# A change to a kernel

A Trainium2 kernel in raw Bass for eight cores. Each change is traced through the code before it is run; then its result is given, and at the end why.

## The inputs

From the reference program:

~~~python
kernel_name = 'mk_vit_tower_cls_d2_tok_img768_r4_a4e19a'
~~~

The reference program's inputs, by name, type and shape, before any split over the cores:

~~~text
x: float32 [16, 3, 128, 128]
cls_tok: float32 [1, 1, 192]
L0_tok_ln1_g: float32 [768]
L0_tok_ln1_b: float32 [768]
L0_tok_W: float32 [768, 192]
L0_tok_b: float32 [192]
L0_tok_ln2_g: float32 [192]
L0_tok_ln2_b: float32 [192]
L0_attn_Wq: float32 [192, 192]
L0_attn_Wk: float32 [192, 192]
L0_attn_Wv: float32 [192, 192]
L0_attn_Wo: float32 [192, 192]
L0_ffn_attn_q: float32 [4, 192, 768]
L0_ffn_attn_k: float32 [4, 192, 768]
L0_ffn_attn_v: float32 [4, 192, 768]
L0_ffn_attn_o: float32 [4, 768, 192]
L0_ffn_ffn_wi: float32 [4, 192, 768]
L0_ffn_ffn_wo: float32 [4, 768, 192]
L0_ffn_ln1: float32 [4, 192]
L0_ffn_ln2: float32 [4, 192]
L0_ffn_ln_f: float32 [192]
L0_ffn_rel_emb: float32 [32, 12]
L0_ffn_gate_w: float32 [2, 192, 8]
L0_ffn_moe_w1: float32 [2, 8, 192, 768]
L0_ffn_moe_w2: float32 [2, 8, 768, 192]
L1_attn_sc_token: float32 [1, 196, 192]
L1_attn_W_qkv: float32 [192, 576]
L1_attn_W_proj: float32 [192, 192]
L1_attn_b_proj: float32 [192]
L1_ffn_w_fc_sh: float32 [192, 192]
L1_ffn_w_proj_sh: float32 [192, 192]
L1_ffn_w1: float32 [8, 192, 192]
L1_ffn_w2: float32 [8, 192, 192]
L1_ffn_router_w: float32 [8, 192]
L1_ffn_balance_bias: float32 [8]
~~~

## The kernel

This version passes the check below. Parts that the changes do not touch are left out, as marked.

~~~python
import numpy as np
import concourse.bass as bass
from concourse import mybir
from contextlib import ExitStack
F32 = mybir.dt.float32
U32 = mybir.dt.uint32
ALU = mybir.AluOpType
ACT = mybir.ActivationFunctionType
AX = mybir.AxisListType
CORES = 8
ALL_IMAGES, SIDE, PATCH, COLORS = 16, 8, 16, 3
IMAGES = ALL_IMAGES // CORES
NP = SIDE * SIDE
N = NP + 1
T = IMAGES * N
D, D0, D1 = 192, 128, 64
PIX = PATCH * PATCH * COLORS
PJ = PIX // 128
HEADS, DH, DK = 12, 16, 64
HP = 32
HG = 128 // HP
NG = HEADS // HG
F, FC = 768, 6
FH = FC // 2
HB = HEADS // 2
# ... lines 26 to 32 left out
NBUCKETS, MAX_DISTANCE = 32, 128
BK = 128 // NBUCKETS
# ... lines 35 to 72 left out
def bucket_one_hot():
# ... lines 74 to 76 left out
    scale = np.float32(np.log(MAX_DISTANCE / exact))
# ... lines 78 to 82 left out
def constants():
    p = np.arange(128)
    ident = p[:, None] == p[None, :]
# ... lines 86 to 94 left out
class Count:
    def __init__(self, sem, per, start=0):
        self.sem, self.per, self.start = sem, per, start
    def at(self, step, n):
        return self.start + step * self.per + n
def wait(eng, c, step, n):
    if c.at(step, n) > 0:
        eng.wait_ge(c.sem, c.at(step, n))
def vit_tower(nc, a, out):
    ctx = ExitStack()
    with ctx:
# ... lines 106 to 109 left out
        def count(name, per=1, start=0):
            return Count(sem(name), per, start)
# ... lines 112 to 114 left out
        ident, halves, causal = cst[:, 0:128], cst[:, 128:256], cst[0:N, 256:256 + N]
        sel = sb("sel", [128, (E + E // 2) * 128])
        bw = sb("bw", [BK * NBUCKETS, 2 * N - 1 + BK * HEADS])
# ... lines 118 to 124 left out
        ug = sb("ug", [128, 2, T])
# ... lines 126 to 128 left out
        rstd = sb("rstd", [128, T])
        half_y = sb("half_y", [128, T])
        y_scaled = sb("y_scaled", [128, 2, T])
        rcol = sb("rcol", [N, IMAGES])
        bias = sb("bias", [N, HEADS, N])
        qT = sb("qT", [128, FC, T])
        kz = sb("kz", [128, FC, IMAGES, 2 * N])
        v = sb("v", [128, IMAGES, F])
        big = sb("big", [128, 9408])
        mx = sb("mx", [N, IMAGES, HEADS])
        sm = sb("sm", [N, IMAGES, HEADS])
# ... lines 140 to 158 left out
        def part(p, *shape):
# ... lines 160 to 166 left out
        P = part(N, 2, IMAGES, HB * N)
        PT = part(128, 2, IMAGES, HB * N)
        cT = part(128, FC, T)
        cR = part(128, 4, FH * N)
        hid = part(128, 4, FC, T)
        cwb = part(128, E, T)
        cut[0] = 0
        X = part(128, PIX)
        Xn = part(128, PIX)
        Xt = part(128, PJ, 128)
        yn = part(128, D0 + 2 * D1)
        cut[0] = 0
        aP = part(N, IMAGES, NG, HG * N)
        aR = part(128, IMAGES, NG * N)
        ayT = part(128, NG, T)
        q3 = part(128, NG * T)
        cut[0] = 0
        bP = part(N, IMAGES, HEADS, KT * SCH)
        bPT = part(SCH, 2, KT, 2 * N)
        kcat = part(128, NG, IMAGES, KEYS)
        cut[0] = 0
        r2 = part(128, E // 2 + 1, 3, T)
        rc = part(128, E // 2, 3, T)
        qz = kz.rearrange("p (g x) i n -> p g (x i n)", g=NG)[:, :, 0:IMAGES * HG * N].rearrange("p g (i n) -> p g i n", i=IMAGES)
        kT = kz.rearrange("p f i n -> p (f i n)")[:, 0:FC * T].rearrange("p (f t) -> p f t", f=FC)
        k3 = qT[:, 0:NG, :]
        yT = qT[:, NG:2 * NG, :]
        bR = qT[:, 0:NG, :]
        pick = ug_next[:, 0, 0:128]
        vz = v[:, :, 0:HEADS * HP].rearrange("p i (h d) -> p i h d", h=HEADS)
        vp = vz[0:N]
        vsp = v[0:SCH, :, HEADS * HP:2 * HEADS * HP].rearrange("p j (h d) -> p j h d", h=HEADS)
        bank = ctx.enter_context(nc.psum_tensor("bank", [128, 8, 512], F32))
# ... lines 200 to 214 left out
        t_var, t_rs = count("t_var"), count("t_rs")
# ... lines 216 to 224 left out
        l_mean = count("l_mean")
        l_xc = count("l_xc", 2)
        l_sq = count("l_sq", 2)
        l_var = count("l_var")
        l_rs = count("l_rs")
        l_done = count("l_done")
# ... lines 231 to 240 left out
        y_half, y_copy, y_0, y_1 = (count(f"y_{x}") for x in ("half", "copy", "0", "1"))
        n_u = count("n_u", 4)
        n_ug = count("n_ug", 4)
        n_sq = count("n_sq", 4, -2)
        n_ms = count("n_ms", 3, -1)
        n_rs = count("n_rs", 2)
        n_rc = count("n_rc")
        n_next = count("n_next", 4)
# ... lines 249 to 256 stand in the diff
        pt_full, pt_ev = count("pt_full", 4), count("pt_ev", 4)
        c_full, c_inv, c_ev = count("c_full", 4), count("c_inv", 4), count("c_ev", 4)
        f_up = count("f_up", 2)
        f_ev0, f_ev1 = count("f_ev0"), count("f_ev1")
        f_dn = count("f_dn")
        g_log, g_sub, g_exp, g_cw, g_cwt, g_cws = (count(f"g_{x}") for x in ("log", "sub", "exp", "cw", "cwt", "cws"))
        g_bc, g_bev = count("g_bc", 3), count("g_bev", 3)
        e_up, e_act = count("e_up", 2 * E), count("e_act", 2 * E)
        e_muld, e_mulp = count("e_muld", E), count("e_mulp", E)
        e_dn = count("e_dn", E - 1)
# ... lines 267 to 283 left out
        r_bc, r_mul = sem("r_bc"), sem("r_mul")
        r_rs, r_shared = sem("r_rs"), sem("r_shared")
        r_res = sem("r_res")
        v_step, a_step = sem("v_step"), sem("a_step")
        def over(x, n):
            return x.unsqueeze(1).broadcast_to([x.shape[0], n, x.shape[1]])
        def chunks(x, n):
            return x[:, 0:n * T].rearrange("p (j t) -> p j t", j=n)
# ... lines 292 to 298 stand in the diff
        SPREAD_BANKS = (6, 7, 2, 3)
        HIDDEN = [((p, k), (p + 1, k), (p + k, 2)) for p in range(0, E // 2, 2) for k in range(2)]
        GROUPS = [(i, g) for i in range(IMAGES) for g in range(NG)]
        def last_use(k):
            name = LOADS[k]
            if name == "tok":
                return t_y, 1
            if name == "a_qv":
# ... lines 307 to 309 left out
            if name == "a_o":
                return y_1.sem, y_1.at(OUTS["a"], 1)
            if name[0] == "o":
                y = y_1 if name[1] == "c" else y_0
                return y.sem, y.at(OUTS["o" + name[-1]], 1)
            if name[:2] == "wc":
                return y_1.sem, y_1.at(OUTS[f"f{name[-1]}"], 1)
            if name[:2] == "wf":
                layer = int(name[2])
                if layer in MOE_LAYERS:
                    return f_dn.sem, f_dn.at(MOE_LAYERS.index(layer), 1)
                return y_0.sem, y_0.at(OUTS[f"f{layer}"], 1)
            if name[0] == "w" and name[2] == "_":
                m, e = MOE_LAYERS.index(int(name[3])), int(name[5])
                if name[1] == "1":
                    return e_up.sem, e_up.at(m, 2 * e + 2)
                if e == E - 1 and m == 0:
                    return y_half.sem, y_half.at(HALVED[f"f{name[3]}"], 1)
                if e == E - 1:
                    return y_0.sem, y_0.at(OUTS[f"f{name[3]}"], 1)
                return e_dn.sem, e_dn.at(m, e + 1)
            c = {"q": q_full, "k": k_full, "v": v_full, "wi": f_up}[name[:-1]]
            return c.sem, c.at(int(name[-1]), c.per)
# ... lines 333 to 336 left out
        def heads_of(u):
            i, g, k = PAIRS[u]
            return [(g * HG + x, slice(x * HP, (x + 1) * HP)) for x in (k, k + 2)]
# ... lines 340 to 345 left out
        def _(sp):
# ... lines 347 to 354 left out
            def sources(name, slot):
# ... lines 356 to 360 left out
                if name == "a_o":
                    first = w[:, 0:D].rearrange("(g r) c -> r g c", g=2)
                    parts = []
                    for x in range(HG):
                        r, dst = slice(x * DH, (x + 1) * DH), slot[x * HP:x * HP + DH, 0:NG * 2 * D0]
# ... lines 366 to 395 left out
            for k, name in enumerate(LOADS):
# ... lines 397 to 400 left out
                if k == 0:
                    sp.dma_start(bw[:, :], a["buckets"]).then_inc(s_bw, 16)
# ... lines 403 to 415 left out
        def loaded(eng, name):
            k = LOAD[name]
            eng.wait_ge(s_w[k % RING], ARRIVED[name])
            return ring[:, k % RING, :]
        @block.gpsimd
        def _(pool):
# ... lines 422 to 441 left out
            pool.tensor_scalar(router, router, -1.0, None, ALU.mult).then_inc(c_cls, 1)
            pool.wait_ge(c_cls, 5)
            def times_gain(gain, layer):
                for c in range(2):
                    pool.tensor_scalar(ug_next[:, c, :], uT[:, c, :], vecs(gain, 2 * layer + c), None,
                                       ALU.mult).then_inc(n_next.sem, 1)
            for layer in range(LAYERS):
# ... lines 449 to 457 left out
                def by_head(u, x, op):
                    h, i = UNITS[u]
                    p = P[:, h, i, :].rearrange("p (h k) -> p h k", h=HB)
                    return pool.tensor_tensor(p, p, x[:, i, h * HB:(h + 1) * HB].unsqueeze(2).broadcast_to([N, HB, N]), op)
# ... lines 462 to 470 left out
                if layer in MOE_LAYERS:
                    m = MOE_LAYERS.index(layer)
                    for e in range(E):
                        wait(pool, g_bev, m, e // 3 + 1)
                        wait(pool, e_act, m, 2 * e + 2)
                        x = hid[:, slot(e), FH:FC, :]
                        pool.tensor_tensor(x, x, over(cwb[:, e, :], FH), ALU.mult).then_inc(e_mulp.sem, 1)
# ... lines 478 to 481 left out
            pool.memset(v[:, :, 0:2 * HEADS * HP].rearrange("p i (h d) -> p i h d", d=HP)[:, :, :, DH:DH + 1], 1.0).then_inc(c_mem, 1)
            wait(pool, y_0, OUTS[f"f{LAYERS - 1}"], 1)
            pool.memset(bP[:, :, :, KEYS:], 0.0)
            pool.tensor_copy(pick.rearrange("p (x c) -> p x c", x=HG), ident[:, DH::HP].unsqueeze(2).broadcast_to([128, HG, HP])).then_inc(c_mem, 1)
            for k in range(2):
# ... lines 487 to 490 left out
                pool.tensor_tensor(y, y, bR[:, g0:g1, i * N:(i + 1) * N], ALU.mult).then_inc(b_nrm, 1)
            pool.wait_ge(r_sqr, 1)
            pool.wait_ge(r_rs, 1)
            pool.tensor_tensor(r2[:, 0, 0:2, :], r2[:, 0, 0:2, :], over(rstd[:, :], 2), ALU.mult).then_inc(r_shared, 1)
        @block.scalar
        def _(act):
            act.dma_start(X[:, 0:PIX // 2], a["patches"][:, 0:PIX // 2]).then_inc(s_x[0], 16)
            steps = [0]
            def power_of(dst, src, power, bias, scale, signal):
                steps[0] += 1
                act.activation(dst, src, ACT.Ln, bias=bias, scale=scale).then_inc(a_step, 1)
                act.wait_ge(a_step, steps[0])
                act.activation(dst, dst, ACT.Exp, scale=power).then_inc(signal, 1)
            def inverse_root(dst, src, eps, signal, scale=1.0):
                power_of(dst, src, -0.5, eps[:, :], scale, signal.sem)
# ... lines 506 to 513 left out
            for j in range(3):
                act.activation(Xt[:, j, :], bank[:, 0, j * 128:(j + 1) * 128], ACT.Identity,
                               scale=vecs("ln1_g", j), bias=vecs("ln1_b", j)).then_inc(t_xa, 1)
# ... lines 517 to 519 left out
            act.activation(hT[:, 0, :].rearrange("p (i n) -> p i n", n=N)[:, :, 1:N],
                           bank[:, 3, 0:128].rearrange("p (i n) -> p i n", n=NP), ACT.Identity,
                           scale=vecs("ln2_g"), bias=vecs("ln2_b")).then_inc(t_ha, 1)
            for s in range(2):
                act.wait_ge(t_bias, s + 1)
                k0, k1 = BSPLIT[s] * BK, min(N, BSPLIT[s + 1] * BK)
                act.activation(bias[:, :, k0:k1], bank[0:N, s, 0:(k1 - k0) * HEADS].rearrange("p (k h) -> p h k", h=HEADS),
                               ACT.Copy).then_inc(t_bev, 1)
            def column_root(layer, eps, scale=1.0):
                wait(act, n_ms, layer, 2)
                inverse_root(rcol[:, :], bank[0:N, 5, 0:IMAGES], eps[0:N], n_rc, scale=scale)
            def ln_block(k):
# ... lines 532 to 535 left out
                if k == 1:
                    inverse_root(rstd[:, :], bank[:, 7, 0:T], eps56, n_rs, scale=1.0 + EPS6)
                    column_root(0, eps56, scale=1.0 + EPS6)
                inverse_root(ln_rstd[:, :], bank[:, 7, 0:T], eps5, l_rs)
            def own_blocks(heads, src, signal):
                for h in heads:
                    r = slice(h * HP, (h + 1) * HP)
                    act.activation(qz[r, :, :, h * N:(h + 1) * N],
                                   src[r, 0:NG * T].rearrange("p (g i n) -> p g i n", g=NG, i=IMAGES),
                                   ACT.Copy).then_inc(signal, 1)
            ln_block(0)
            act.wait_ge(c_mem, 1)
            for i in range(IMAGES):
                act.wait_ge(a_s, i + 1)
                act.activation(aP[:, i].rearrange("p g (x q) -> p x g q", x=HG),
                               bank[0:N, A_SCORES[i]:A_SCORES[i] + HG, 0:NG * N].rearrange("p x (g q) -> p x g q", g=NG), ACT.Square,
                               scale=DH ** -0.5, bias=ones[0:N, 0:1]).then_inc(a_sqr, 1)
# ... lines 553 to 563 left out
            def t5_root(layer, which):
                wait(act, n_ms, layer, 1 + 2 * which)
                inverse_root(rstd[:, :], bank[:, 6 if which else 7, 0:T], eps6, n_rs)
                if not which and layer < LAYERS:
                    column_root(layer, eps6)
            def exp(layer, u):
                h, i = UNITS[u]
                wait(act, p_sub, layer, u + 1)
                act.activation(P[:, h, i, :], P[:, h, i, :], ACT.Exp).then_inc(p_exp.sem, 1)
            for layer in range(LAYERS):
                if layer:
                    t5_norm(layer, 0)
                else:
                    act.wait_ge(c_mem, 4)
                for h in range(2):
                    wait(act, q_full, layer, h + 1)
                    act.activation(qT[:, h * FH:(h + 1) * FH, :], chunks(bank[:, h], FH), ACT.Copy).then_inc(q_ev.sem, 1)
                def values(u):
# ... lines 582 to 598 stand in the diff
                    t5_squares(layer, 1)
                    wait(act, f_up, layer, 1)
                    act.activation(hid[:, 0, 0:FH, :], chunks(bank[:, 4], FH), ACT.Relu).then_inc(f_ev0.sem, 1)
                    t5_root(layer, 1)
                else:
                    t5_norm(layer, 1)
                    m = MOE_LAYERS.index(layer)
                    wait(act, g_sub, m, 1)
                    act.activation(gw[:, :, 1:2], gw[:, :, 0:1], ACT.Exp).then_inc(g_exp.sem, 1)
                    ready(ACT.Gelu)
                    def spread_weights(k):
                        n = min(3, E - 3 * k)
                        wait(act, g_bc, m, k + 1)
                        act.activation(cwb[:, 3 * k:3 * k + n, :], chunks(bank[:, 6 + k % 2], n), ACT.Copy).then_inc(g_bev.sem, 1)
                    for e in range(E):
                        for s in range(2):
# ... lines 615 to 619 left out
                            act.activation(hid[:, slot(e), s * FH:(s + 1) * FH, :],
                                           chunks(bank[:, (0, 4)[e % 2] + s], FH), ACT.Gelu).then_inc(e_act.sem, 1)
# ... lines 622 to 626 left out
            for g in range(NG):
                act.wait_ge(b_sc, 1)
                for i in range(IMAGES):
                    act.activation(kcat[:, g, i, 0:SC], bank[:, g, 0:SC], ACT.Copy).then_inc(b_sca, 1)
# ... lines 631 to 634 left out
            act.activation(rq[:, :], bank[0:N, 3, 0:IMAGES], ACT.Copy, scale=DH ** -0.5).then_inc(b_rq, 1)
            act.wait_ge(b_rq, 1)
            def exps(u):
                i, s = u // HB, 2 * (u % HB)
                act.wait_ge(b_mx, u + 1)
                for k in range(2):
                    last = act.activation(bP[:, i, s + k, 0:KEYS], bank[0:N, 2 * (u % AHEAD) + k, 0:KEYS], ACT.Exp,
                                          scale=rq[:, i:i + 1] if undivided(u) else 1.0, bias=mx[:, i, s + k:s + k + 1])
# ... lines 643 to 648 left out
            for u in range(0, BU, 2):
# ... lines 650 to 653 left out
                act.activation(bPT[:, 0].rearrange("p t n -> p (t n)"), bank[0:SCH, transposed_bank(u), 0:KT * 2 * N],
                               ACT.Copy).then_inc(b_pa, 1)
# ... lines 656 to 663 left out
            power_of(rcol[:, :], bank[0:N, 5, 2 * IMAGES * E:2 * IMAGES * E + IMAGES], -0.5, eps5[0:N], 1.0, r_col)
            act.wait_ge(r_col, 1)
            for i in range(IMAGES):
                act.activation(lg[:, i, :], bank[0:N, 5, i * E:(i + 1) * E], ACT.Exp, scale=rcol[:, i:i + 1]).then_inc(r_exp, 1)
            wait(act, l_var, 3, 1)
            power_of(rstd[:, :], bank[:, 7, 0:T], -1.0, eps5[:, :], 1.0, r_rs)
            for p in range(E // 2 + 1):
                act.wait_ge(r_up, p + 1)
                n = 3 if p else 2
                act.activation(r2[:, p, 0:n, :], chunks(bank[:, p], n), ACT.Relu).then_inc(r_rel, 1)
# ... lines 674 to 676 left out
        def _(dve):
            steps = [0]
            def step(ins):
# ... lines 680 to 684 left out
            halves_of_x = [slice(h * PIX // 2, (h + 1) * PIX // 2) for h in range(2)]
# ... lines 686 to 688 left out
            step(last)
            dve.bn_aggr(out=mv[:, :], in_=st[:, :, :].rearrange("p s c -> p (s c)")).then_inc(t_var.sem, 1)
            wait(dve, t_rs, 0, 1)
            for h in range(2):
                dve.tensor_scalar(Xn[:, halves_of_x[h]], X[:, halves_of_x[h]], mv[:, 0:1], rs[:, :],
                                  ALU.subtract, ALU.mult).then_inc(t_xn, 1)
            dve.wait_ge(s_vec, NVECS)
            dve.wait_ge(t_tr, 2)
            for j in range(3, PJ):
                dve.tensor_scalar(Xt[:, j, :], bank[:, 1, (j - 3) * 128:(j - 2) * 128], vecs("ln1_g", j), vecs("ln1_b", j),
                                  ALU.mult, ALU.add).then_inc(t_xd, 1)
            dve.wait_ge(t_y, 1)
            yt = bank[:, 2, 0:D]
            step(dve.bn_stats(out=st[:, 0, :], in_=yt))
            dve.bn_aggr(out=mv[:, :], in_=st[:, 0, :]).then_inc(t_var.sem, 1)
            wait(dve, t_rs, 1, 1)
            for c0, c1, n in ((0, 0, D), (D, D0, D1)):
                dve.tensor_scalar(yn[:, c0:c0 + n], yt[:, c1:c1 + n], mv[:, 0:1], rs[:, :],
                                  ALU.subtract, ALU.mult).then_inc(t_yn, 1)
            dve.wait_ge(t_yt, 1)
            dve.tensor_scalar(hT[:, 1, :].rearrange("p (i n) -> p i n", n=N)[:, :, 1:N],
                              bank[:, 4, 0:128].rearrange("p (i n) -> p i n", n=NP), vecs("ln2_g", 1), vecs("ln2_b", 1),
                              ALU.mult, ALU.add).then_inc(t_hd, 1)
            def divided(layer):
                wait(dve, n_rs, layer, 2)
                wait(dve, n_ug, layer, 4)
                for c in range(2):
                    dve.tensor_tensor(xn[:, c, :], ug[:, c, :], rstd[:, :], ALU.mult).then_inc(g_xn.sem, 1)
            def ln_block(k, meanwhile=None):
# ... lines 718 to 722 left out
                if k == 1:
                    wait(dve, l_xc, k, 2)
                    for c in range(2):
                        dve.tensor_scalar(ug[:, c, :], xc[:, c, :], vecs("t5_ln1", c), None, ALU.mult).then_inc(n_ug.sem, 1)
                wait(dve, l_rs, k, 1)
                dve.tensor_tensor(uT[:, :, :], xc[:, :, :], over(ln_rstd[:, :], 2), ALU.mult).then_inc(l_done.sem, 1)
# ... lines 729 to 735 left out
            dve.tensor_tensor(k3, chunks(bank[:, 1], NG), over(ln_rstd[:, :], NG), ALU.mult).then_inc(a_kd, 1)
            dve.wait_ge(a_q, 1)
            dve.tensor_tensor(q3.rearrange("p (g t) -> p g t", g=NG), chunks(bank[:, 0], NG), over(ln_rstd[:, :], NG),
                              ALU.mult).then_inc(a_qr, 1)
            dve.wait_ge(a_v, 1)
            dve.wait_ge(c_mem, 3)
            dve.tensor_copy(vp[:, :, :, 0:DH], bank[0:N, 2, 0:IMAGES * D].rearrange("p (i h d) -> p i h d", i=IMAGES, h=HEADS)
                            ).then_inc(a_vd, 1)
            for i in range(IMAGES):
                dve.wait_ge(a_sqr, i + 1)
                p = aP[:, i].rearrange("p g (x q) -> p (g x) q", x=HG)
                dve.scalar_tensor_tensor(p, p, 1.0, over(causal, HEADS), ALU.add, ALU.mult).then_inc(a_p, 1)
            for i in range(IMAGES):
                dve.wait_ge(a_y, i + 1)
                dve.wait_ge(a_r, i + 1)
                dve.tensor_tensor(ayT[:, :, i * N:(i + 1) * N], bank[:, A_Y[i], 0:NG * N].rearrange("p (g q) -> p g q", g=NG),
                                  aR[:, i, :].rearrange("p (g q) -> p g q", g=NG), ALU.mult).then_inc(a_yd, 1)
# ... lines 753 to 757 left out
            def residual(layer, which, c, src):
                n = 2 * which + c + 1
                if which and layer not in MOE_LAYERS:
                    wait(dve, n_rs, layer, 2)
                    step(dve.tensor_tensor(y_scaled[:, c, :], src, rstd[:, :], ALU.mult))
# ... lines 763 to 767 left out
                    wait(dve, n_next, layer, n)
                if c:
                    add()
                if more:
                    gain = vecs("t5_ln1", 2 * (layer + 1) + c) if which else vecs("t5_ln2", 2 * layer + c)
                    dve.scalar_tensor_tensor(ug[:, c, :], src, gain, ug_next[:, c, :], ALU.mult, ALU.add).then_inc(n_ug.sem, 1)
                if not c:
                    add()
# ... lines 776 to 783 stand in the diff
                wait(dve, p_add, layer, u + 1)
                dve.tensor_reduce(mx[:, i, h * HB:(h + 1) * HB], P[:, h, i, :].rearrange("p (h k) -> p h k", h=HB), AX.X, ALU.max,
                                  negate=True).then_inc(p_max.sem, 1)
            def best_two(src, found=None):
                for i in range(IMAGES):
                    last = dve.max(top[:, i, :], src[:, i, :])
                step(last)
                if found:
# ... lines 792 to 794 left out
                step(last)
                step(dve.tensor_copy(idf[:, :, :], idx[:, :, :]))
            def one_hot(i, place, then, op, dst):
                if place:
                    return dve.tensor_scalar(dst[:, i, :], iot[:, i, :], idf[:, i, 1:2], then, ALU.is_equal, op)
                return dve.scalar_tensor_tensor(dst[:, i, :], iot[:, i, :], idf[:, i, 0:1], then, ALU.is_equal, op)
            dve.wait_ge(t_bev, 2)
            for layer in range(LAYERS):
                wait(dve, n_rs, layer, 1)
                if layer == 0:
                    dve.wait_ge(c_mem, 4)
                for h in range(2):
                    wait(dve, k_full, layer, h + 1)
                    dve.tensor_tensor(kT[:, h * FH:(h + 1) * FH, :], chunks(bank[:, 2 + h], FH), over(rstd[:, :], FH),
                                      ALU.mult).then_inc(k_ev.sem, 1)
                wait(dve, n_rc, layer, 1)
# ... lines 811 to 836 stand in the diff
                    residual(layer, 0, c, bank[:, c, 0:T])
                moe = layer in MOE_LAYERS
                if moe:
                    m = MOE_LAYERS.index(layer)
                    divided(layer)
                    wait(dve, n_rs, layer, 2)
                    for s, f_ev in enumerate((f_ev0, f_ev1)):
                        wait(dve, f_up, layer, s + 1)
                        dve.scalar_tensor_tensor(hid[:, DENSE, s * FH:(s + 1) * FH, :], chunks(bank[:, 4 + s], FH), 0.0,
                                                 over(rstd[:, :], FH), ALU.max, ALU.mult).then_inc(f_ev.sem, 1)
                else:
                    wait(dve, f_up, layer, 2)
                    dve.tensor_scalar(hid[:, 0, FH:FC, :], chunks(bank[:, 5], FH), 0.0, None, ALU.max).then_inc(f_ev1.sem, 1)
                if moe:
# ... lines 851 to 857 left out
                    for i in range(IMAGES):
                        last = one_hot(i, 1, gw[:, i, 1:2], ALU.mult, m2)
                    step(last)
# ... lines 861 to 863 left out
                    step(last)
                    dve.tensor_tensor(cw, m1[:, :, :], gw[:, :, 2:3].broadcast_to([N, IMAGES, E]), ALU.mult).then_inc(g_cw.sem, 1)
                    wait(dve, g_cwt, m, 1)
                    dve.tensor_copy(cwT[0:E, :], bank[0:E, 6, 256:256 + T]).then_inc(g_cws.sem, 1)
                    for e in range(E):
                        wait(dve, g_bev, m, e // 3 + 1)
                        wait(dve, e_act, m, 2 * e + 1)
                        x = hid[:, slot(e), 0:FH, :]
                        dve.tensor_tensor(x, x, over(cwb[:, e, :], FH), ALU.mult).then_inc(e_muld.sem, 1)
# ... lines 873 to 880 left out
            step(dve.tensor_tensor(xn[:, :, :], uT[:, :, :], over(rstd[:, :], 2), ALU.mult))
            for c in range(2):
                dve.scalar_tensor_tensor(hT[:, c, :], xn[:, c, :], vecs("ln_f", c), hT[:, c, :], ALU.mult, ALU.add).then_inc(f_res, 1)
            dve.wait_ge(c_mem, 7)
            dve.wait_ge(f_res, 2)
            def shared_values():
                dve.wait_ge(b_sc, 2)
                dve.tensor_copy(vsp[:, :, :, 0:DH], bank[0:SCH, 5, 0:2 * D].rearrange("p (j h d) -> p j h d", j=2, h=HEADS)
# ... lines 889 to 894 left out
            dve.tensor_tensor(kcat[:, :, :, SC:KEYS], bank[:, 4, 0:NG * T].rearrange("p (g i n) -> p g i n", g=NG, i=IMAGES),
                              by_token(slice(0, 128)), ALU.mult).then_inc(b_kd, 1)
            dve.wait_ge(b_qkv, 2)
            for h in (1, 3):
                r = slice(h * HP, (h + 1) * HP)
                dve.scalar_tensor_tensor(qz[r, :, :, h * N:(h + 1) * N],
                                         bank[r, 6, 0:NG * T].rearrange("p (g i n) -> p g i n", g=NG, i=IMAGES), DH ** -0.5,
                                         by_token(slice(h * HP, (h + 1) * HP)), ALU.mult, ALU.mult).then_inc(b_qd, 1)
            def largest(u):
                i, s = u // HB, 2 * (u % HB)
                dve.wait_ge(b_s, u + 1)
                b0 = 2 * (u % AHEAD)
                m = mx[:, i, s:s + 2]
                last = dve.tensor_reduce(m, bank[0:N, b0:b0 + 2, 0:KEYS], AX.X, ALU.max, negate=True)
                if undivided(u):
                    step(last)
                    dve.wait_ge(b_rq, 1)
                    last = dve.tensor_scalar(m, m, rq[:, i:i + 1], None, ALU.mult)
                last.then_inc(b_mx, 1)
            def raw(k):
                dve.wait_ge(b_y, (HB, 2 * HB - 2)[k])
                dve.tensor_copy(*context(*NORMED[k])).then_inc(b_raw, 1)
            for u in range(AHEAD):
                largest(u)
            dve.wait_ge(b_qkv, 4)
            dve.tensor_copy(vp[:, :, :, 0:DH], bank[0:N, 7, 0:IMAGES * D].rearrange("p (i h d) -> p i h d", i=IMAGES, h=HEADS)
                            ).then_inc(b_vd, 1)
            for u in range(BU):
                if u + AHEAD < BU and not u % 2:
                    largest(u + AHEAD)
                if u % 2:
# ... lines 926 to 929 left out
                    if u + AHEAD < BU:
                        largest(u + AHEAD)
                if u == HB:
# ... lines 933 to 937 left out
            dve.tensor_tensor(y, x, bR[:, g0:g1, i * N:(i + 1) * N], ALU.mult).then_inc(b_end, 1)
# ... lines 939 to 947 left out
            step(dve.tensor_scalar(lg[:, :, :], lg[:, :, :], 1.0, None, ALU.add))
            step(dve.reciprocal(lg[:, :, :], lg[:, :, :]))
            step(dve.tensor_tensor(cw, lg[:, :, :], over(vecs("balance", 0, E)[0:N], IMAGES), ALU.add))
            best_two(cw)
            for place, m in enumerate((m1, m2)):
                for i in range(IMAGES):
                    last = dve.scalar_tensor_tensor(m[:, i, :], iot[:, i, :], idf[:, i, place:place + 1], lg[:, i, :],
                                                    ALU.is_equal, ALU.mult)
            step(last)
            step(dve.tensor_tensor(m1[:, :, :], m1[:, :, :], m2[:, :, :], ALU.add))
            step(dve.reduce_sum(gw[:, :, 0], m1[:, :, :], AX.X))
            step(dve.tensor_scalar(gw[:, :, 0:1], gw[:, :, 0:1], 1e-20, None, ALU.add))
            step(dve.reciprocal(gw[:, :, 1:2], gw[:, :, 0:1]))
            dve.tensor_tensor(cw_by_tile, m1[:, :, :].unsqueeze(2).broadcast_to([N, IMAGES, HG, E]),
                              gw[:, :, 1:2].unsqueeze(2).broadcast_to([N, IMAGES, HG, E]), ALU.mult).then_inc(r_cw, 1)
            dve.wait_ge(r_rs, 1)
            dve.wait_ge(r_cwt, 1)
            dve.tensor_tensor(cwT[:, :], bank[:, 5, 256:256 + T], rstd[:, :], ALU.mult).then_inc(r_cws, 1)
            for p in range(E // 2):
                dve.wait_ge(r_sqr, p + 2)
                dve.wait_ge(r_bc, p + 1)
                spread = chunks(bank[:, SPREAD_BANKS[p]], 3)
                for a, b in ((0, 1), (1, 3)) if p == 0 else ((0, 3),):
                    dve.tensor_tensor(rc[:, p, a:b], r2[:, p + 1, a:b], spread[:, a:b], ALU.mult).then_inc(r_mul, 1)
# ... lines 972 to 976 left out
        def _(pe):
            def mm(dst, lhs, rhs, start, stop):
                return pe.matmul(dst, lhs, rhs, start=start, stop=stop)
# ... lines 980 to 982 left out
            def chunk1(b, terms, start=True, stop=True, at=0):
                for j, (w, x) in enumerate(terms):
                    half = (at + j) % 2
                    r = slice(half * D1, (half + 1) * D1)
# ... lines 987 to 995 left out
            def whole(b, w, x, at, n):
                for j in range(at, at + n):
                    last = mm(bank[:, b, 0:T], w[:, j * 128:(j + 1) * 128], x[:, j, :], j == 0, j == FC - 1)
                return last
            def back(name, b, w, x, n):
                for c, y in enumerate((y_0, y_1)):
                    for k in range(n):
                        at = (2 * k + c) * D0
                        last = mm(bank[:, b + c, 0:T], w[:, at:at + D0], x[:, k, :], k == 0, k == n - 1)
# ... lines 1005 to 1010 left out
            def column_moments(layer):
                for i in range(IMAGES):
                    n, dst = slice(i * N, (i + 1) * N), bank[0:N, 5, i:i + 1]
# ... lines 1014 to 1022 left out
            for s in range(2):
                pe.wait_ge(t_xn, s + 1)
                for c in range(3):
                    j = 3 * s + c
                    last = pe.transpose(bank[:, s, c * 128:(c + 1) * 128], Xn[:, j * 128:(j + 1) * 128], ident)
                last.then_inc(t_tr, 1)
            w = loaded(pe, "tok")
            mm(bank[:, 2, 0:D], ident, vecs("tok_b", 0, D), True, False)
            for j in range(PJ):
                if j < 3:
                    pe.wait_ge(t_xa, j + 1)
                else:
                    pe.wait_ge(t_xd, j - 2)
                last = mm(bank[:, 2, 0:D], Xt[:, j, :], w[:, j * D:(j + 1) * D], False, j == PJ - 1)
            last.then_inc(t_y, 1)
            pe.wait_ge(s_bw, 16)
            for s in range(2):
                for g in range(BSPLIT[s], BSPLIT[s + 1]):
                    k = (g - BSPLIT[s]) * BK * HEADS
                    last = mm(bank[0:N, s, k:k + BK * HEADS], bw[:, N - 1 - g * BK:2 * N - 1 - g * BK], bw[:, 2 * N - 1:],
                              True, True)
                last.then_inc(t_bias, 1)
            keep_warm(4, 5)
            pe.wait_ge(t_yn, 2)
            for c in range(2):
                last = pe.transpose(bank[:, 3 + c, 0:128], yn[:, c * 128:(c + 1) * 128], ident)
            last.then_inc(t_yt, 1)
            keep_warm(3, 5)
            def ln_mean(k):
                moments(6, hT).then_inc(l_mean.sem, 1)
            def ln_var(k):
# ... lines 1054 to 1060 left out
            def keys_and_queries(bk, wk, bq, wq, x, norm, signals):
                n = HEADS * HP
                for g in range(NG):
                    mm(bank[:, bk, g * T:(g + 1) * T], wk[:, g * 128:(g + 1) * 128], x[:, 0, :], g == 0, False)
                ln_var(norm)
                for g in range(NG):
                    mm(bank[:, bq, g * T:(g + 1) * T], wq[:, g * 128:(g + 1) * 128], x[:, 0, :], g == 0, False)
                for g in range(NG):
                    at, end = slice(n + g * 128, n + (g + 1) * 128), g == NG - 1
                    last_k = mm(bank[:, bk, g * T:(g + 1) * T], wk[0:D1, at], x[0:D1, 1, :], False, end)
                    last_q = mm(bank[:, bq, g * T:(g + 1) * T], wq[D1:128, at], x[D1:128, 1, :], False, end)
                last_k.then_inc(signals[0], 1)
                last_q.then_inc(signals[1], 1)
            def values(b, w, images=range(IMAGES)):
                for i in images:
                    dst, n = bank[0:N, b, i * D:(i + 1) * D], slice(i * N, (i + 1) * N)
                    mm(dst, uT[:, 0, n], w[:, 0:D], True, False)
                    last = mm(dst, uT[:, 1, n], w[:, D:2 * D], False, True)
                return last
            w, wk = loaded(pe, "a_qv"), loaded(pe, "a_k")
            wait(pe, l_xc, 0, 2)
            pe.wait_ge(t_bev, 2)
            keys_and_queries(1, wk, 0, w, xc, 0, (a_k, a_q))
            wait(pe, l_done, 0, 1)
            values(2, w[:, 2 * HEADS * HP:]).then_inc(a_v, 1)
            pe.wait_ge(a_qr, 1)
            pe.wait_ge(a_kd, 1)
            for i in range(IMAGES):
                if i:
                    pe.wait_ge(a_vd, 1)
                for g in range(NG):
                    for x in range(HG):
                        r = slice(x * HP, (x + 1) * HP)
# ... lines 1094 to 1109 left out
            w = loaded(pe, "a_o")
            keep_warm(4, 3)
            pe.wait_ge(a_yd, IMAGES)
            back("a", 0, w, ayT, NG)
            keep_warm(3, 3)
            pe.wait_ge(a_res, 2)
            ln_mean(1)
            keep_warm(5, 3)
            def project0(w, x, b, s, among=None):
                for j in range(FH):
                    if among and j == 1:
                        among()
                    k = s * FH + j
                    mm(bank[:, b, j * T:(j + 1) * T], w[:, k * 128:(k + 1) * 128], x[:, 0, :], j == 0, False)
            def project1_both(w, x, b, signal):
                for j in range(FH):
                    for s in range(2):
                        r = slice(s * D1, (s + 1) * D1)
                        last = mm(bank[:, b + s, j * T:(j + 1) * T], w[r, F + j * 128:F + (j + 1) * 128], x[r, 1, :],
                                  False, j == FH - 1)
                        if j == FH - 1:
                            last.then_inc(signal.sem, 1)
            def squares(layer, which):
                if layer or which:
                    wait(pe, n_sq, layer, 2 * which + 2)
                    moments(6 if which else 7, sq).then_inc(n_ms.sem, 1)
                else:
                    ln_var(1)
# ... lines 1138 to 1150 stand in the diff
                       p.rearrange("p (j k q) -> p k j q", j=FH, k=2)[:, k], True, True)
                for x in range(HB):
                    j, k = divmod(x, 2)
                    at = (h * HB + x) * DK
# ... lines 1155 to 1170 stand in the diff
                project0(wq, ug, 0, 0)
                if layer and layer - 1 == MOE_LAYERS[0]:
                    add_halves(f"f{layer - 1}", 2)
                project0(wq, ug, 1, 1)
                squares(layer, 0)
                column_moments(layer)
                wk = loaded(pe, f"k{layer}")
                if layer:
                    wait(pe, n_u, layer - 1, 4)
                wait(pe, n_ug, layer, 2)
                for s in range(2):
                    project0(wk, ug, 2 + s, s)
                project1_both(wk, ug, 2, k_full)
                project1_both(wq, ug, 0, q_full)
                wv = loaded(pe, f"v{layer}")
                def values0(h, i):
                    mm(bank[0:N, VBANK[h][i], 0:F // 2], ug[:, 0, i * N:(i + 1) * N], wv[:, h * F // 2:(h + 1) * F // 2],
                       True, False)
                def values1(i):
                    for h in range(2):
                        r = slice(h * D1, (h + 1) * D1)
# ... lines 1192 to 1219 stand in the diff
                both_ev(2)
                whole(0, w, cT, 0, FH)
                whole(1, wc, cT, 0, FH)
                both_ev(4)
                whole(0, w, cT, FH, FH).then_inc(y_0.sem, 1)
                whole(1, wc, cT, FH, FH).then_inc(y_1.sem, 1)
                wi = loaded(pe, f"wi{layer}")
                wait(pe, n_ug, layer, 3)
                moe = layer in MOE_LAYERS
                project0(wi, ug, 4, 0)
                project0(wi, ug, 5, 1, (lambda: squares(layer, 1)) if moe else None)
                wait(pe, n_ug, layer, 4)
                project1_both(wi, ug, 4, f_up)
                if not moe:
                    squares(layer, 1)
                if layer not in MOE_LAYERS:
                    wf, wc, x = loaded(pe, f"wf{layer}"), loaded(pe, f"wc{layer}"), hid[:, 0]
                    wait(pe, f_ev0, layer, 1)
                    whole(2, wf, x, 0, FH)
                    wait(pe, f_ev1, layer, 1)
                    whole(2, wf, x, FH, FH).then_inc(y_0.sem, 1)
                    whole(3, wc, x, 0, FC).then_inc(y_1.sem, 1)
                    continue
                m, wf = MOE_LAYERS.index(layer), loaded(pe, f"wf{layer}")
                pe.wait_ge(c_cls, 3)
                wait(pe, g_xn, m, 1)
                def gates():
                    wait(pe, g_xn, m, 2)
                    for i in range(IMAGES):
                        n = slice(i * N, (i + 1) * N)
# ... lines 1250 to 1253 left out
                def two_up(g):
                    pair = [(e, loaded(pe, f"w1_{layer}_{e}"), (0, 4)[e % 2]) for e in (2 * g, 2 * g + 1)]
                    for e, w, b in pair:
# ... lines 1257 to 1261 left out
                        project0(w, xn, b, 0)
                        if e == 0:
                            gates()
                        project0(w, xn, b + 1, 1)
                    for e, w, b in pair:
                        project1_both(w, xn, b, e_up)
                def two_down(g):
                    pair = [(e, blocks(loaded(pe, f"w2_{layer}_{e}"), hid[:, slot(e)], FC), e == E - 1)
# ... lines 1270 to 1297 left out
                for i in range(IMAGES):
                    last = pe.transpose(bank[:, 6, 256 + i * N:256 + (i + 1) * N], cw_wide[:, i, :], ident[0:N, 0:N])
# ... lines 1300 to 1326 left out
            w = loaded(pe, "b_sc")
            wk = loaded(pe, "b_k")
            sc, wv = w[:, 0:2 * SC], w[:, 2 * SC:]
            n = HEADS * HP
            for g in range(NG):
                mm(bank[:, g, 0:SC], wk[:, g * 128:(g + 1) * 128], sc[:, 0:SC], True, False)
            for g in range(NG):
                r = slice(g % 2 * D1, (g % 2 + 1) * D1)
                last = mm(bank[:, g, 0:SC], wk[r, n + g * 128:n + (g + 1) * 128], sc[r, SC:2 * SC], False, True)
# ... lines 1336 to 1381 left out
            def b_values(u):
# ... lines 1383 to 1386 left out
                at = (i * NG + g) * N
# ... lines 1388 to 1405 left out
            values(7, wv, (1,)).then_inc(b_qkv, 1)
# ... lines 1407 to 1429 left out
            for k in range(NG):
                if k == NG - 1:
                    pe.wait_ge(b_end, 1)
                for c in range(2):
                    at = (2 * k + c) * D0
# ... lines 1435 to 1485 left out
            for j in range(3):
                for q, of in enumerate(HIDDEN):
                    if q >= 2 and j == 0:
                        pe.wait_ge(r_rel, q + 1)
                    p, part = of[j]
# ... lines 1491 to 1533 left out
    for layer in range(LAYERS):
# ... lines 1535 to 1539 left out
    for m, layer in enumerate(MOE_LAYERS):
# ... lines 1541 to 1581 left out
~~~

## The check

Each version is built for the chip and then run in the instruction-level simulator with its race detector on. The run must end, and the outputs must be finite and agree with the reference within bounds. A version can fail by a data race, a semaphore race, a deadlock, NaN or inf, wrong values, a read of memory that it has not written, or a refusal by the build. The simulator fills memory that was never written with NaN and refuses most reads of bytes that still belong to an earlier tile.

## Change 1, to the kernel above

~~~diff
--- before.py
+++ after.py
@@ -249,8 +249,8 @@
         g_xn = count("g_xn", 2)
         q_full, q_ev = count("q_full", 2), count("q_ev", 2)
         k_full, k_ev = count("k_full", 2), count("k_ev", 2)
-        v_full, v_act, v_dve = count("v_full", 4), count("v_act", 3), count("v_dve")
-        s_part, s_full = count("s_part", 4), count("s_full", 4)
+        v_full, v_ev = count("v_full", 4), count("v_ev", 4)
+        s_full = count("s_full", 4)
         p_add = count("p_add", 4)
         p_max, p_sub = count("p_max", 4), count("p_sub", 4)
         p_exp = count("p_exp", 4)
@@ -292,7 +292,8 @@
         A_SCORES, A_Y, A_SUMS = (4, 0), (4, 6), (5, 7)
         UNITS = [(h, i) for h in range(2) for i in range(IMAGES)]
         VBANK = ((4, 5), (6, 7))
-        V_DONE = ((v_act, 1), (v_act, 2), (v_dve, 1), (v_act, 3))
+        V_ORDER = (0, 2, 1, 3)
+        T_BANKS = (0, 2, 1, 3)
         BU = HB * IMAGES
         PAIRS = [(0, g, k) for k in range(2) for g in range(NG)] + [(1, g, k) for g in range(NG) for k in range(2)]
         AHEAD = 3
@@ -582,17 +583,16 @@
                     h, i = UNITS[u]
                     wait(act, v_full, layer, 2 * i + h + 1)
                     act.activation(v[0:N, i, h * HB * DK:(h + 1) * HB * DK], bank[0:N, VBANK[h][i], 0:HB * DK], ACT.Copy,
-                                   scale=rcol[:, i:i + 1]).then_inc(v_act.sem, 1)
+                                   scale=rcol[:, i:i + 1]).then_inc(v_ev.sem, 1)
                 def inverse_sums(u):
                     wait(act, c_full, layer, u + 1)
                     power_of(cR[:, u, :], bank[:, 4 + u, FH * N:2 * FH * N], -1.0, 0.0, 1.0, c_inv.sem)
                 wait(act, n_rc, layer, 1)
                 for u in range(3):
                     exp(layer, u)
-                values(0)
+                    values(V_ORDER[u])
+                values(V_ORDER[3])
                 exp(layer, 3)
-                values(1)
-                values(3)
                 for u in range(4):
                     inverse_sums(u)
                 if layer not in MOE_LAYERS:
@@ -776,8 +776,9 @@
             def biased(layer, u):
                 h, i = UNITS[u]
                 wait(dve, s_full, layer, u + 1)
-                dve.scalar_tensor_tensor(P[:, h, i, :], bank[0:N, u, 0:HB * N], rcol[:, i:i + 1],
-                                         bias[:, h * HB:(h + 1) * HB, :].rearrange("p h k -> p (h k)"),
+                dve.scalar_tensor_tensor(P[:, h, i, :].rearrange("p (j k q) -> p k j q", j=FH, k=2),
+                                         bank[0:N, u % 2:4:2, 0:FH * N].rearrange("p k (j q) -> p k j q", j=FH), rcol[:, i:i + 1],
+                                         bias[:, h * HB:(h + 1) * HB, :].rearrange("p (j k) q -> p k j q", j=FH),
                                          ALU.mult, ALU.add).then_inc(p_add.sem, 1)
             def largest(layer, u):
                 h, i = UNITS[u]
@@ -811,26 +812,22 @@
                 def transposed(u):
                     h, i = UNITS[u]
                     wait(dve, pt_full, layer, u + 1)
-                    dve.tensor_copy(PT[0:N, h, i, :], bank[0:N, u, 0:HB * N]).then_inc(pt_ev.sem, 1)
+                    dve.tensor_copy(PT[0:N, h, i, :], bank[0:N, T_BANKS[u], 0:HB * N]).then_inc(pt_ev.sem, 1)
                 def contexts(u):
                     h, i = UNITS[u]
                     wait(dve, c_inv, layer, u + 1)
                     dve.tensor_tensor(cT[:, h * FH:(h + 1) * FH, i * N:(i + 1) * N],
                                       bank[:, 4 + u, 0:FH * N].rearrange("p (j n) -> p j n", j=FH),
                                       cR[:, u, :].rearrange("p (j n) -> p j n", j=FH), ALU.mult).then_inc(c_ev.sem, 1)
-                for u in range(4):
+                for u in range(3):
                     biased(layer, u)
                     largest(layer, u)
                 transposed(0)
-                transposed(1)
-                h, i = UNITS[2]
-                wait(dve, v_full, layer, 2 * i + h + 1)
-                dve.tensor_scalar(v[0:N, i, h * HB * DK:(h + 1) * HB * DK], bank[0:N, VBANK[h][i], 0:HB * DK], rcol[:, i:i + 1], None,
-                                  ALU.mult).then_inc(v_dve.sem, 1)
-                transposed(2)
-                contexts(0)
-                transposed(3)
+                biased(layer, 3)
+                largest(layer, 3)
                 for u in range(1, 4):
+                    transposed(u)
+                for u in range(4):
                     contexts(u)
                 for c in range(2):
                     wait(dve, (y_0, y_1)[c], OUTS[f"o{layer}"], 1)
@@ -1138,13 +1135,14 @@
             def transposed(layer, u):
                 h, i = UNITS[u]
                 wait(pe, p_exp, layer, u + 1)
+                wait(pe, p_add, layer, 3 + u // 2)
                 for k in range(HB):
-                    last = pe.transpose(bank[0:N, u, k * N:(k + 1) * N], P[:, h, i, k * N:(k + 1) * N], ident[0:N, 0:N])
+                    last = pe.transpose(bank[0:N, T_BANKS[u], k * N:(k + 1) * N], P[:, h, i, k * N:(k + 1) * N], ident[0:N, 0:N])
                 last.then_inc(pt_full.sem, 1)
             def contexts(layer, u):
                 h, i = UNITS[u]
                 wait(pe, pt_ev, layer, u + 1)
-                wait(pe, V_DONE[u][0], layer, V_DONE[u][1])
+                wait(pe, v_ev, layer, V_ORDER.index(u) + 1)
                 p = PT[:, h, i, :]
                 for k in range(2):
                     mm(bank[k * DK:(k + 1) * DK, 4 + u, FH * N:2 * FH * N], ones[:, 0:DK],
@@ -1155,16 +1153,14 @@
                     last = mm(bank[k * DK:(k + 1) * DK, 4 + u, j * N:(j + 1) * N], v[:, i, at:at + DK], p[:, x * N:(x + 1) * N],
                               True, True)
                 last.then_inc(c_full.sem, 1)
-            def scores(layer, h, part):
-                if part:
-                    wait(pe, s_part, layer, 2 * h + 2)
+            def scores(layer, u):
+                h, i = UNITS[u]
+                n = slice(i * N, (i + 1) * N)
                 for j in range(FH):
-                    for i in range(IMAGES):
-                        k, n = (part + i) % 2, slice(i * N, (i + 1) * N)
-                        r, x = slice(k * DK, (k + 1) * DK), 2 * j + k
-                        last = mm(bank[0:N, 2 * h + i, x * N:(x + 1) * N], qT[r, h * FH + j, n], kT[r, h * FH + j, n], True, True)
-                        if j == FH - 1:
-                            last.then_inc((s_full if part else s_part).sem, 1)
+                    for k in range(2):
+                        r = slice(k * DK, (k + 1) * DK)
+                        last = mm(bank[0:N, u % 2 + 2 * k, j * N:(j + 1) * N], qT[r, h * FH + j, n], kT[r, h * FH + j, n], True, True)
+                last.then_inc(s_full.sem, 1)
             for layer in range(LAYERS):
                 wq = loaded(pe, f"q{layer}")
                 wait(pe, n_ug, layer, 1)
@@ -1192,28 +1188,31 @@
                         mm(bank[0:N, VBANK[h][i], 0:F // 2], ug[r, 1, i * N:(i + 1) * N], wv[r, F:F + F // 2],
                            False, True).then_inc(v_full.sem, 1)
                 values0(0, 0)
-                for h in range(2):
-                    wait(pe, k_ev, layer, h + 1)
-                    wait(pe, q_ev, layer, 2)
-                    scores(layer, h, 0)
-                for h in range(2):
-                    scores(layer, h, 1)
+                for u in range(2):
+                    wait(pe, k_ev, layer, u + 1)
+                    wait(pe, q_ev, layer, u + 1)
+                    scores(layer, u)
                 values0(1, 0)
+                wait(pe, p_add, layer, 1)
+                scores(layer, 2)
                 wait(pe, n_rs, layer, 1)
                 wait(pe, n_rc, layer, 1)
                 if layer == 0:
                     wait(pe, l_rs, 1, 1)
                 values0(0, 1)
-                values0(1, 1)
+                wait(pe, p_add, layer, 2)
+                scores(layer, 3)
                 values1(0)
                 transposed(layer, 0)
+                values0(1, 1)
                 transposed(layer, 1)
                 values1(1)
+                contexts(layer, 0)
                 transposed(layer, 2)
-                contexts(layer, 0)
+                contexts(layer, 1)
                 transposed(layer, 3)
-                for u in range(1, 4):
-                    contexts(layer, u)
+                contexts(layer, 2)
+                contexts(layer, 3)
                 w, wc = loaded(pe, f"o{layer}"), loaded(pe, f"oc{layer}")
                 def both_ev(n):
                     wait(pe, c_ev, layer, n)
~~~

### Trace

1. The hunks in order.
- Counters: `v_act`, `v_dve` and `s_part` go; `v_ev` (4 per layer) comes; `s_full` stays.
- Constants: `V_DONE` is replaced by `V_ORDER = (0, 2, 1, 3)` and `T_BANKS = (0, 2, 1, 3)`.
- ACT: all four `values` run there, interleaved with `exp`, signalling `v_ev`.
- DVE `biased`: reads two banks, `u % 2` and `u % 2 + 2`, 195 columns each, and writes P in (k j q) order.
- DVE loop: `transposed` reads `T_BANKS[u]`; `biased(3)` moves behind `transposed(0)`; the V scaling leaves.
- PE `transposed`: writes `T_BANKS[u]`, with an added `p_add` wait. `contexts`: waits on `v_ev`.
- PE `scores`: one unit per call, bank by k.
- PE sequence: scores, values, transposes and contexts are reordered.

2. Layout of `scores`. UNITS is (0,0), (0,1), (1,0), (1,1), with N=65 and FH=3. Unit 0 writes bank 0 (k=0) and bank 2 (k=1), columns 0, 65 and 130, ending at 195. Unit 1 writes banks 1 and 3, unit 2 banks 0 and 2, unit 3 banks 1 and 3. Do two row tiles meet in one bank? k=0 uses rows 0 to 63 and goes only to banks 0 and 1; k=1 uses rows 64 to 127 and goes only to banks 2 and 3. The Trainium skill's PSUM page calls writes from two row tiles of one tiling mode into one bank × quadrant at the same time a collision; here `u % 2 + 2 * k` separates them. Each matmul is start and stop, so cleared written-bits harm no open group.

3. First use of those banks. Q stands in banks 0 and 1, K in 2 and 3. Unit 0 waits `k_ev` 1 (bank 2 drained) and `q_ev` 1 (bank 0 drained), and reads only the h=0 halves of qT and kT, which those counts cover. ACT may still read bank 1 and DVE bank 3, but unit 0 writes neither. Unit 1 waits for 2 and 2, freeing banks 1 and 3. Units 2 and 3 need h=1, covered by the same waits. The projection matmuls of the other row half in bank 1 finished before ACT could read them.

4. Reuse. `wait(pe, p_add, layer, 1)` stands before `scores(layer, 2)`: `biased(0)` has read banks 0 and 2. `p_add` 2 stands before `scores(layer, 3)`: `biased(1)` has read 1 and 3. While DVE reads one pair, PE writes the other. The reuse is ordered.

5. `biased`. Is the head mapping right? Head x = 2j+k is at bank `u % 2 + 2 * k`, column j*65. The output view `"p (j k q) -> p k j q"` puts it at (2j+k)*65, as `by_head` and `transposed` read it. The bias view `"p (j k) q -> p k j q"` picks head h*6+2j+k. All shapes are [65, 2, 3, 65]. `bank[0:N, u%2:4:2, ...]` gives banks 0,2 or 1,3.

6. Legality of that operand. It has partitions plus three free dims, each step inside a partition; the step of two banks is 1024 elements. Only in0 is in PSUM; `bias` and `rcol` are in SBUF at partition 0. The kernel's `b_qd` instruction is also a `scalar_tensor_tensor` on p g i n views with three free dims, and `largest` in the last block reads two banks at once. The output is fp32 in SBUF. The operand is legal on the printed evidence.

7. Transposes. Unit 0 goes to bank 0, unit 1 to 2, unit 2 to 1, unit 3 to 3. `wait(pe, p_add, layer, 3 + u // 2)` asks 3, 3, 4, 4. Banks 0 and 2 were last read by `biased(2)` (`p_add` 3), banks 1 and 3 by `biased(3)` (`p_add` 4). Can `transposed(1)` in bank 2 meet `biased(3)`? That reads banks 1 and 3, so no. `transposed(2)` in bank 1 waits for `p_add` 4. DVE reads the same `T_BANKS[u]` after `pt_full` u+1, by which time PE is on another bank.

8. V order. `values1(0)` raises `v_full` to 1 (bank 4) and 2 (bank 6); `values1(1)` to 3 (bank 5) and 4 (bank 7). ACT waits 2*i+h+1: unit 0 for 1, unit 2 for 2, unit 1 for 3, unit 3 for 4, in its program order 0, 2, 1, 3. `V_ORDER.index(u) + 1` gives 1, 3, 2, 4 for units 0 to 3. Each `contexts(u)` overwrites bank 4+u = VBANK[h][i] only after exactly that bank was evacuated, and reads the v columns it produced. `v_ev` has one incrementing engine, in queue order, so no semaphore race appears.

9. Moved `values0(1, 1)`. It starts bank 7 after `transposed(0)`; `n_rs`, and `l_rs` in layer 0, were waited for earlier, and it still precedes `values1(1)`. Nothing printed between them writes bank 7. `values0(0, 1)` into bank 5 remains behind `n_rc`. `values0(1, 0)` into bank 6 now follows unit 1's waits for `k_ev` 2 and `q_ev` 2, so it keeps the waits it had before.

10. Is there a cycle? PE: scores 0, 1; `p_add` 1; scores 2; `p_add` 2; scores 3; `values1(0)`. DVE's `biased(0)` to `biased(2)` need `s_full` 1 to 3 only. `transposed(0)` on PE then needs `p_exp` 1 and `p_add` 3, both available. DVE blocks on `pt_full` 1, gets it, then finds `s_full` 4 already issued before it. ACT: exp 0, values(0) with `v_full` 1, exp 1. PE `transposed(1)` needs `p_exp` 2: available. ACT values(2) needs `v_full` 2, issued; exp 2. PE: `values1(1)`, contexts 0 on `pt_ev` 1 and `v_ev` 1, `transposed(2)` on `p_exp` 3 and `p_add` 4. `contexts(1)` needs `pt_ev` 2 and `v_ev` 3; ACT values(1) has its `v_full` 3. ACT values(3), then exp 3, release `transposed(3)`. The last contexts need `pt_ev` 4, which DVE gives before its first `contexts`. No cycle closes. The Pool subtract loop is left out; the printed counters imply `p_max` to `p_sub` in unit order, still served.

11. Ends and next layer. `inverse_sums(u)` waits `c_full` u+1, DVE `contexts(u)` waits `c_inv`. The output projection writes banks 0 and 1 after PE's `contexts(3)` waited `pt_ev` 4, so all transposes were read. P of the next layer is rewritten by DVE, which has waited for `pt_full` 4; v is rewritten by ACT after `c_full` 4; PT after a later `pt_full`, behind the old contexts on PE, whose matmuls complete in order. No write-after-read gap remains.

12. Removed names. No printed line after the change uses `s_part`, `v_act`, `v_dve` or `V_DONE`. Left-out lines cannot be checked for them. The semaphore count falls by two and no buffer grows.

13. Weighing. No fault was found. The riskiest new access is the reuse of score banks by transposes while `biased(3)` is still pending; `wait(pe, p_add, layer, 3 + u // 2)` with `T_BANKS` closes it. The forecast is that the version will pass.

Verdict before the run: it passes the check (chance of passing: 90 in 100).

### Result

The version was refused by the build.

~~~text
AssertionError: scalar_tensor_tensor: in1 lowers to [[780, 65], [65, 2], [130, 3], [1, 65]], which has 3 free dimensions of more than one element; the compiler back end takes at most two besides the partition dimension (contiguous dimensions merge: slice or rearrange the operand so that they do, or issue one scalar_tensor_tensor per outer index) (the compiler back end: "ScalarTensorTensor instruction requires 2D or 3D inputs")
  line 1576, in kernel: vit_tower(nc, a, out)
  line 676, in vit_tower: @block.vector
  line 823, in _: biased(layer, u)
  line 779, in biased: dve.scalar_tensor_tensor(P[:, h, i, :].rearrange("p (j k q) -> p k j q", j=FH, k=2),
~~~

## Trying a fix

The message names in1 of the `scalar_tensor_tensor` in `biased`: [780, 65] is the partition dimension, then k [65, 2], j [130, 3] and q [1, 65]. The bias view `"p (j k) q -> p k j q"` of the change puts k outside j, so neither pair merges: three free dimensions, two allowed. The output view has the same steps 65, 130 and 1. Only in0 fits, since j and q merge to 195 columns. Step 6 judged the operand legal by `b_qd`, whose printed `qz` view merges g (step 520) with i (two of step 260). A repair needs at most two free dimensions in all three operands. One instruction per k does this and keeps the banks and head order; only the second raises `p_add`, keeping four per layer.

~~~diff
--- before.py
+++ after.py
@@ -777,8 +777,11 @@
                 h, i = UNITS[u]
                 wait(dve, s_full, layer, u + 1)
-                dve.scalar_tensor_tensor(P[:, h, i, :].rearrange("p (j k q) -> p k j q", j=FH, k=2),
-                                         bank[0:N, u % 2:4:2, 0:FH * N].rearrange("p k (j q) -> p k j q", j=FH), rcol[:, i:i + 1],
-                                         bias[:, h * HB:(h + 1) * HB, :].rearrange("p (j k) q -> p k j q", j=FH),
-                                         ALU.mult, ALU.add).then_inc(p_add.sem, 1)
+                for k in range(2):
+                    last = dve.scalar_tensor_tensor(P[:, h, i, :].rearrange("p (j k q) -> p k j q", j=FH, k=2)[:, k],
+                                                    bank[0:N, u % 2 + 2 * k, 0:FH * N].rearrange("p (j q) -> p j q", j=FH),
+                                                    rcol[:, i:i + 1],
+                                                    bias[:, h * HB:(h + 1) * HB, :].rearrange("p (j k) q -> p k j q", j=FH)[:, k],
+                                                    ALU.mult, ALU.add)
+                last.then_inc(p_add.sem, 1)
             def largest(layer, u):
                 h, i = UNITS[u]
~~~

Each instruction now has j and q alone as free dimensions: output and bias step 130 and 1, the bank 65 and 1. The two write disjoint heads. The new risk is that `p_add` stands for two reads of different banks; the Vector queue is FIFO, and `best_two` already lets its last instruction signal for both. The counts stay four per layer. A fault hidden behind the refusal remains possible, but the recounted waits of the new order close, so passing is likely. Chance of passing: 88 in 100.

The patched version passed the check.

The run confirms that one instruction per k clears the refusal and that a single increment of `p_add` after the second suffices under the race detector; the patched version was not run on a chip. The patch cures the fault. It gives up the single instruction that read two banks, so each unit now takes two. The banks, the head order and the waits of the change stay. No other printed place needs the mend.

## Why change 1 failed

The deciding rule is the one the message gives for `scalar_tensor_tensor`: after contiguous dimensions merge, an operand may keep at most two free dimensions besides the partitions. Before the change, `bias` was flattened by `"p h k -> p (h k)"` and `P[:, h, i, :]` was taken as it stood, so each was one contiguous run of 390 elements.

On a chip. The build refuses this version, so no program exists and nothing reaches a chip.

The trace in hindsight. Step 6 asked whether memory, partitions and steps were allowed, but never how many free dimensions remain in each operand after merging. Its "three free dims" counts the view of in0 as written. After merging, in0 is a bank step of 1024 taken twice and 195 contiguous elements, so that operand fits. The output and in1 keep all three, and the step did not count them before it took the instruction as legal.

Its precedents do not vouch for those two operands. The output of `b_qd` keeps two free dimensions once merged, and its PSUM input is contiguous over g, i and n. `largest` shows that two banks can be read at once, but it is a `tensor_reduce` whose input has two free dimensions.

Step 5 used the very view that was refused to check the head order, and gave the shapes as [65, 2, 3, 65]. Writing the steps beside those counts would have shown the fault. The build stopped before anything tested the steps on banks, counters and order; the passing run of the patched version, which keeps those lines, bears them out for the simulator.

To carry over. When a change gives an operand of `scalar_tensor_tensor` a new view, by a `rearrange`, a slice or a broadcast, write each operand's [step, count] list, merge what is contiguous, and check that at most two free dimensions remain. A passing instruction is a precedent only after its own views have been merged the same way.
